# A change to a kernel

A Trainium2 kernel in raw Bass. Each change is traced through the code before it is run; then its result is given, and at the end why.

## The inputs

From the reference program:

~~~python
kernel_name = 'mk_adaln_d1_jaxref_r8_41a9a2'
_drawn_inputs = setup_inputs
def setup_inputs(seed: int=0):
    np.random.seed(seed)
    _w = jnp.asarray
    def _L0_attn_setup():
        import jax, jax.numpy as jnp
        import numpy as np
        NUM_HEADS = 16
        key = jax.random.key(seed)
        k1, k2, k3 = jax.random.split(key, 3)
        B, S, H = (2, 256, 256)
        x = jax.random.normal(k1, (B, S, H), dtype=jnp.float32)
        lim_qkv = (6.0 / (H + 3 * H)) ** 0.5
        lim_out = (6.0 / (H + H)) ** 0.5
        Wqkv = jax.random.uniform(k2, (3 * H, H), jnp.float32, -lim_qkv, lim_qkv)
        bqkv = jnp.zeros((3 * H,), jnp.float32)
        Wout = jax.random.uniform(k3, (H, H), jnp.float32, -lim_out, lim_out)
        bout = jnp.zeros((H,), jnp.float32)
        return {'x': x, 'Wqkv': Wqkv, 'bqkv': bqkv, 'Wout': Wout, 'bout': bout}
    _L0_attn_in = _L0_attn_setup()
    def _L0_ffn_setup():
        import jax, jax.numpy as jnp
        import numpy as np
        E, H, I = (8, 256, 512)
        TOP_K = 1
        B, S = (1, 256)
        key = jax.random.key(seed)
        ks = jax.random.split(key, 7)
        std = 0.02
        return {'hidden_states': jax.random.normal(ks[0], (B, S, H), dtype=jnp.float32), 'router_w': jax.random.normal(ks[1], (E, H), dtype=jnp.float32) * std, 'gate_up_proj': jax.random.normal(ks[2], (E, H, 2 * I), dtype=jnp.float32) * std, 'down_proj': jax.random.normal(ks[3], (E, I, H), dtype=jnp.float32) * std, 'shared_gate_w': jax.random.normal(ks[4], (H, I), dtype=jnp.float32) * std, 'shared_up_w': jax.random.normal(ks[5], (H, I), dtype=jnp.float32) * std, 'shared_down_w': jax.random.normal(ks[6], (I, H), dtype=jnp.float32) * std}
    _L0_ffn_in = _L0_ffn_setup()
    _L0_c = _w((lambda *s: np.random.randn(*s).astype(np.float32) * 0.05)(4, 256))
    _L0_wmod = _w((lambda *s: np.random.randn(*s).astype(np.float32) * 0.05)(256, 6 * 256) * 256 ** (-0.5))
    _d = {'L0_attn_x': _L0_attn_in['x'], 'L0_attn_Wqkv': _L0_attn_in['Wqkv'], 'L0_attn_bqkv': _L0_attn_in['bqkv'], 'L0_attn_Wout': _L0_attn_in['Wout'], 'L0_attn_bout': _L0_attn_in['bout'], 'L0_ffn_router_w': _L0_ffn_in['router_w'], 'L0_ffn_gate_up_proj': _L0_ffn_in['gate_up_proj'], 'L0_ffn_down_proj': _L0_ffn_in['down_proj'], 'L0_ffn_shared_gate_w': _L0_ffn_in['shared_gate_w'], 'L0_ffn_shared_up_w': _L0_ffn_in['shared_up_w'], 'L0_ffn_shared_down_w': _L0_ffn_in['shared_down_w'], 'L0_c': _L0_c, 'L0_wmod': _L0_wmod}
    _x0 = _d['L0_attn_x']
    _d['L0_attn_x'] = jax.random.normal(jax.random.fold_in(jax.random.key(seed), 1), (4, 512, 256), dtype=_x0.dtype)
    del _x0
    return _d
def setup_inputs(seed=0):
    import zlib
    import numpy as np
    out = dict(_drawn_inputs(seed))
    spreads = {'L0_attn_bqkv': (0.0, 0.309), 'L0_attn_bout': (0.0, 0.332)}
    factors = {'L0_ffn_router_w': 8.0,
     'L0_ffn_gate_up_proj': 8.0,
     'L0_ffn_down_proj': 8.0,
     'L0_ffn_shared_gate_w': 8.0,
     'L0_ffn_shared_up_w': 8.0,
     'L0_ffn_shared_down_w': 8.0}
    for name, (base, spread) in spreads.items():
        noise = np.random.default_rng([zlib.crc32(name.encode()), seed]).standard_normal(out[name].shape)
        drawn = base * np.exp(spread * noise) if base else spread * noise
        out[name] = jnp.asarray(drawn.astype(out[name].dtype))
    for name, factor in factors.items():
        out[name] = (out[name] * factor).astype(out[name].dtype)
    return out
~~~

## The kernel

This version passes the check below. Parts that the changes do not touch are left out, as marked.

~~~python
import numpy as np
import concourse.bass as bass
from concourse import mybir
from contextlib import ExitStack
F32, F16, BF16, I32 = mybir.dt.float32, mybir.dt.float16, mybir.dt.bfloat16, mybir.dt.int32
U32 = mybir.dt.uint32
ALU = mybir.AluOpType
ACT = mybir.ActivationFunctionType
AX = mybir.AxisListType
P = 128
B, S, H = 4, 512, 256
NH, HD = 16, 16
E, I = 8, 512
TT = S // P
NT = B * TT
KC = H // P
# ... lines 17 to 21 left out
WX = 2 * WE
OOB = 1 << 20
NEG = -1e30
UNITS = 11
BU = 4 * UNITS
LAG = 3 * UNITS
ONES = float(np.frombuffer(np.float16([1.0, 1.0]).tobytes(), np.float32)[0])
CUM = [4, 8, 10, 11]
STEP = 1024
# ... lines 31 to 37 left out
NG = 4
# ... lines 39 to 46 left out
SIDE = [(13, "max", 0, 1), (4, "v", 1, 0), (5, "stats1", 2, 0), (6, "v", 1, 1),
        (9, "attn", -1, 0), (10, "norm1", 2, 0), (11, "attn", -1, 1),
        (15, "turn", 2, 0), (17, "turn", 2, 1), (19, "out", -1, 0), (21, "out", -1, 1),
        (22, "stats2", -1, 0), (23, "qk", 2, 0), (25, "scale2", -1, 0), (25, "qk", 2, 1), (34, "max", 1, 0),
        (27, "scale2", -1, 1), (29, "scale2", -1, 2), (29, "qk", 2, 2),
        (31, "scale2", -1, 3), (31, "qk", 2, 3),
        (20, "bias", 0, 0), (37, "h2", -1, 0), (39, "h2", -1, 1),
        (42, "route", -1, 0), (2, "expo", -2, 0), (4, "score", -2, 0), (6, "rows", -2, 0), (8, "rows", -2, 1)]
# ... lines 55 to 70 stand in the diff
def build(nc, x, wqkvT, bqkv, bqkc, woutT, bout, rwT, gup, down, sgw, suw, sdw, cT, wmod, out):
    ctx = ExitStack()
    with ctx:
        def sb(name, shape, dt=F32):
            return ctx.enter_context(nc.sbuf_tensor(name, shape, dt))
        def sem(name):
            return ctx.enter_context(nc.semaphore(name))
        qk_d = nc.dram_tensor("qk_d", [2, 2, NH, 3, HD, S], F16).ap()
# ... lines 79 to 82 left out
        W = sb("W", [P, (E + 1) * WX + GAP], F16)
# ... lines 84 to 98 left out
        ident = sb("ident", [P, P])
        ident16 = sb("ident16", [P, P], F16)
        identb = sb("identb", [P, P], BF16)
        maskb = sb("maskb", [P, P], BF16)
# ... lines 103 to 116 left out
        cs = sb("cs", [P, 2, KC, B])
# ... lines 118 to 129 left out
        rw16 = sb("rw16", [P, 2, KC, E], F16)
        lg = sb("lg", [P, NT, E])
        mx = sb("mx", [P, 2, 2, 32])
# ... lines 133 to 138 stand in the diff
        wtop = sb("wtop", [P, NT])
        oh16 = sb("oh16", [P, NT, E], F16)
        cmpc = sb("cmpc", [P, E, NT])
# ... lines 142 to 161 left out
        at = [0]
        def early(cols, dt=F32):
            n = cols * (2 if dt == F32 else 1)
            v = W[:, at[0]:at[0] + n]
            at[0] += n
            return v.bitcast(F32) if dt == F32 else v
# ... lines 168 to 171 left out
        q32 = h32
        bvb = early(H)
        qk16 = early(4 * 2 * S, F16).rearrange("p (a c n) -> p a c n", a=4, c=2)
        qs, ks, v1 = [], [], []
        for _ in range(2):
            qs.append(early(NH * S, F16).rearrange("p (h two n) -> p h two n", two=2, n=S))
# ... lines 178 to 187 stand in the diff
              for j in range(TT)]
        wm = stage[:, :, :].rearrange("p a b -> p (a b)").rearrange("p (k n) -> p k n", k=KC)
        hs = h2T[:, :, :, :].rearrange("p a b c -> p (a b c)").bitcast(F32)
# ... lines 191 to 193 left out
        mraw = hs[0:B, 0:4 * H]
# ... lines 195 to 197 left out
        hT = ffn[:, 4 * I:8 * I].bitcast(F16).rearrange("p (s f n) -> p s f n", s=2, f=FC)
        yo = ffn[:, 8 * I:9 * I].rearrange("p (r n) -> p r n", r=2)
        xT = [h2T[:, 0, n, S:2 * S] for n in range(2)]
        ry = [h2T[:, n // 2, n % 2, 2 * S:3 * S].bitcast(F32) for n in range(YR)]
        rhT = hT.rearrange("p s f n -> p (s f n)").rearrange("p (r s f n) -> p r s f n", r=4, s=2, f=FC)[:, 0:2]
# ... lines 203 to 208 stand in the diff
        s_c = sem("s_c")
        s_wm = sem("s_wm")
        s_wmr = sem("s_wmr")
# ... lines 212 to 217 left out
        s_col = sem("s_col")
        s_zero = sem("s_zero")
        s_mp = sem("s_mp")
        s_mr = sem("s_mr")
# ... lines 222 to 226 left out
        s_wl = sem("s_wl")
# ... lines 228 to 230 left out
        s_xt = sem("s_xt")
        s_h1h = sem("s_h1h")
        s_h32 = sem("s_h32")
# ... lines 234 to 239 stand in the diff
        s_xb = sem("s_xb")
        s_qkw = [[sem(f"s_qkw{r}_{f}") for f in range(2)] for r in range(2)]
        s_stk = [[sem(f"s_stk{r}_{f}") for f in range(2)] for r in range(2)]
        s_s1 = sem("s_s1")
        s_mx = sem("s_mx")
# ... lines 245 to 247 left out
        s_ng = [[sem(f"s_ng{r}_{f}") for f in range(2)] for r in range(2)]
        s_st = sem("s_st")
        s_exp = sem("s_exp")
        s_msk = sem("s_msk")
        s_pv = sem("s_pv")
        s_ote = sem("s_ote")
# ... lines 254 to 314 left out
        s_ry = sem("s_ry")
        s_rye = sem("s_rye")
        s_add = [sem(f"s_add{r}") for r in range(YR)]
# ... lines 318 to 324 stand in the diff
        def released(job, c, k):
            return {"down": (s_ye, TT * c + 2 * (k + 1)),
                    "max": (s_neg, 2 * c + k + 1), "v": (s_v, TT * c + 2 * (k + 1)),
                    "attn": (s_atl, KC * c + k + 1), "turn": (s_h32, KC * c + k + 1),
                    "out": (s_x2, TT * c + 2 * (k + 1)), "qk": (s_q32, 4 * c + k + 1),
# ... lines 330 to 352 left out
        def _(sp):
            sp.dma_start(x_sb[:, 0:TT, :], x[0].rearrange("(t p) n -> p t n", p=P)).then_inc(s_x[0], 16)
            sp.dma_start(cs[:, 0], cT.rearrange("(k p) b -> p k b", p=P)).then_inc(s_c, 16)
            wmod_v = wmod.rearrange("(k p) n -> p k n", p=P)
            sp.dma_start(wm[:, :, 0:2 * H], wmod_v[:, :, 0:2 * H]).then_inc(s_wm, 16)
# ... lines 358 to 361 left out
            sp.dma_start(wm[:, :, 2 * H:6 * H], wmod_v[:, :, 2 * H:6 * H]).then_inc(s_wmr, 16)
# ... lines 363 to 367 left out
            def qk_out(b, f):
                r = b % 2
                for a, j, part in ((0, 0, 0), (0, 2, 0), (1, 0, 2), (1, 1, 2), (0, 1, 1), (1, 2, 3)):
                    if (a, j) == (0, 0):
# ... lines 372 to 378 stand in the diff
                if b == 0 and f == 0:
                    sp.wait_ge(s_zero, 1)
                if b == 1 and f == 0:
                    sp.wait_ge(s_const, 4)
                    sp.wait_ge(s_zero, 2)
                if b >= 2:
                    sp.wait_ge(s_st, BU * (b - 2) + BU // 2 * (f + 1))
                hp = slice(4 * f, 4 * f + 4)
                for par in range(2):
                    for a, dst in ((0, qs[r][:, :, par]), (1, ks[r])):
                        src = qk_d[r, a].rearrange("(h two) j d n -> two (j d) h n", two=2)[par]
                        sp.dma_start(dst[64 * par:64 * par + 3 * HD, hp], src[:, hp]).then_inc(s_stk[r][f], 16)
            def mod_rows(b):
# ... lines 392 to 394 left out
                sp.dma_start(bc[:, r, :], mod_d[b, 0:3 * H].partition_broadcast(P)).then_inc(s_bc[r], 16)
            def maxima_out(b, f):
                sp.wait_ge(s_neg, 2 * b + f + 1)
                sp.dma_start(ng_d[b % 2, f].rearrange("s p q -> p s q"), negm[:, :, :]).then_inc(s_ngw, 16)
            def maxima(b, f):
                r = b % 2
                sp.wait_ge(s_ngw, 16 * (2 * b + f + 1))
                src = ng_d[r, f].rearrange("s (two i t) q -> two s i (t q)", two=2, i=4)
                for par in range(2):
                    sp.dma_start(qs[r][P - 2:P, 4 * f:4 * f + 4, par], src[par]).then_inc(s_ng[r][f], 16)
            def stage_load(k):
                e, u = unit_list[unit(k)]
                if k == 0:
                    sp.wait_ge(s_mp, 1)
                if k >= 3:
                    sp.wait_ge(*low_done(k - 3))
                dst, s = staged(k), s_eld[k % 3]
                if e == E and u < 2:
                    dst = dst.rearrange("p s n -> p (s n)")
                    sp.dma_start(dst[:, 0:I], sgw[u * P:(u + 1) * P, :]).then_inc(s, 16)
                    sp.dma_start(dst[:, I:2 * I], suw[u * P:(u + 1) * P, :]).then_inc(s, 16)
                elif e == E:
                    sp.dma_start(dst, sdw.rearrange("(f p) n -> p f n", p=P)).then_inc(s, 32)
                elif u < 2:
                    sp.dma_start(dst, gu_v[e, u].rearrange("p (s n) -> p s n", s=4)).then_inc(s, 32)
                else:
                    sp.dma_start(dst, dn_v[e]).then_inc(s, 32)
# ... lines 422 to 424 left out
            def halves_in(k):
                e, u = unit_list[unit(k)]
                c = place(e)
                dst = W[:, c:c + WX].rearrange("p (s n) -> p s n", s=2)[:, :, STEP * u:STEP * (u + 1)]
                sp.dma_start(dst, w_d[k]).then_inc(s_wld, 16)
            def rows_out(b):
                sp.wait_ge(s_rows, TT * (b + 1))
                sp.dma_start(h2_d[S * b:S * (b + 1), 0:H].rearrange("(t p) n -> p t n", p=P),
# ... lines 433 to 435 left out
            qk_out(0, 1)
            stacks(0, 1)
# ... lines 438 to 447 stand in the diff
                stage_load(k + 3)
            sp.wait_ge(s_m4, 1)
# ... lines 450 to 509 left out
        def _(po):
            g = nc.gpsimd
            n_po = [0]
            def link(ins):
                n_po[0] += 1
                ins.then_inc(s_po, 1)
                po.wait_ge(s_po, n_po[0])
            link(g.memset(ident[:, :], 0.0))
            link(g.affine_select(out=ident[:, :], in_=ident[:, :], compare_op=ALU.not_equal, fill=1.0,
                                 base=0, pattern=[[-1, P]], channel_multiplier=1))
# ... lines 520 to 534 stand in the diff
                g.memset(ones16[:, :], 1.0)
                g.memset(onesE[:, :], 1.0)
                link(g.memset(tri16[:, :], 1.0))
                g.affine_select(out=tri16[:, :], in_=tri16[:, :], compare_op=ALU.is_ge, fill=0.0,
                                base=-1, pattern=[[1, P]], channel_multiplier=-1)
                g.iota(iw_i[:, :], pattern=[[-1, E]], base=E, channel_multiplier=0)
                g.iota(ij_i[:, :], pattern=[[P, NT]], base=0, channel_multiplier=0)
                g.iota(il_i[:, :], pattern=[[1, P]], base=0, channel_multiplier=0)
                g.iota(id_i[:, :], pattern=[[P, NT]], base=1, channel_multiplier=1)
                link(g.iota(it_i[:, :], pattern=[[1, RT]], base=0, channel_multiplier=0))
                g.tensor_copy(iw[:, :], iw_i[:, :])
                g.tensor_copy(ij[:, :], ij_i[:, :])
                g.tensor_copy(il[:, :], il_i[:, :])
                g.tensor_copy(idp[:, :], id_i[:, :])
                link(g.tensor_copy(it[:, :], it_i[:, :]))
                g.tensor_scalar(itp[:, :], it[:, :], float(P), 0.0, ALU.mult, ALU.add).then_inc(s_const, 1)
# ... lines 551 to 555 left out
            def modulation_rows(part):
                if part == 0:
                    po.wait_ge(s_mr, 2)
                    g.tensor_copy(m4[:, H:2 * H], mraw[:, H:2 * H])
                    g.tensor_scalar(m4[:, 2 * H:3 * H], mraw[:, 2 * H:3 * H], 1.0, 0.0, ALU.add, ALU.add)
                gate = slice(3 * H * part, 3 * H * part + H)
                sign, size = m4t[:, 0:H], m4t[:, H:2 * H]
                link(g.tensor_scalar(sign, mraw[:, gate], 0.0, 2.0, ALU.is_ge, ALU.mult))
                link(g.tensor_scalar(sign, sign, -1.0, 0.0, ALU.add, ALU.add))
                link(g.tensor_tensor(size, mraw[:, gate], sign, ALU.mult))
                link(g.tensor_scalar(size, size, 0.25, 0.0, ALU.max, ALU.add))
                i = g.tensor_tensor(m4[:, gate], sign, size, ALU.mult)
                if part == 0:
                    link(i)
                else:
                    i.then_inc(s_m4, 1)
                    po.wait_ge(s_m4, 1)
            def h_low(b, k):
                po.wait_ge(s_h32, KC * b + k + 1)
                if b and k == 0:
                    po.wait_ge(s_qkv, 6 * b)
# ... lines 577 to 586 stand in the diff
                if b == 0:
                    po.wait_ge(s_bias, 48)
                link(g.tensor_tensor(bga, boutb, bc[:, b % 2, 0:H], ALU.mult))
                for t in range(TT):
                    i = g.tensor_tensor(x_sb[:, TT * b + t], x_sb[:, TT * b + t], bga, ALU.add)
                link(i)
                g.tensor_copy(ve1[0:1, 0:1], ve1[0:1, 0:1]).then_inc(s_xb, 1)
            def mask(G, j):
                po.wait_ge(s_exp, UNITS * G + CUM[j])
# ... lines 596 to 598 left out
            def modulate2(b, t):
                po.wait_ge(s_hm, TT * b + t + 1)
                link(g.tensor_tensor(h2f[:, t], h2f[:, t], bc[:, b % 2, 2 * H:3 * H], ALU.mult))
                g.tensor_tensor(h2f[:, t], h2f[:, t], bc[:, b % 2, H:2 * H], ALU.add).then_inc(s_h2, 1)
            def rows(b, t):
                n = TT * b + t
                po.wait_ge(s_srow, b + 1)
                if b and t == 0:
# ... lines 607 to 617 stand in the diff
                        more_constants()
                    if b < 0 and n in (30, 36):
                        modulation_rows(n == 36)
                    if b >= 0 and n % UNITS + 1 in CUM:
                        mask(NG * b + n // UNITS, CUM.index(n % UNITS + 1))
# ... lines 623 to 654 left out
            for r in range(RT):
                po.wait_ge(s_rye, r + 1)
                g.indirect_dma_start(out.rearrange("b s n -> (b s) n"),
                                     bass.IndirectOffsetOnAxis(ap=sidx[:, r:r + 1].bitcast(U32), axis=0),
                                     ry[r % YR], None, bounds_check=B * S - 1, oob_is_err=False,
                                     compute_op=ALU.add).then_inc(s_add[r % YR], 16)
# ... lines 661 to 665 left out
        def _(ac):
            a = nc.scalar
            ac.wait_ge(s_c, 16)
            a.activation(cs[:, 1], cs[:, 0], ACT.Silu).then_inc(s_sc, 1)
            ac.wait_ge(s_wq, 16)
            a.activation(wq16[:, 0], wq_s, ACT.Copy, scale=WS).then_inc(s_wh, 1)
            def other_high():
                ac.wait_ge(s_wo, 32)
                a.activation(wo16[:, 0], wo_s, ACT.Copy, scale=WS).then_inc(s_wh, 1)
                a.activation(rw16[:, 0], rw_s[:, :, :], ACT.Copy, scale=WS).then_inc(s_wh, 1)
            def h_parts(b, k):
                ac.wait_ge(s_xt, KC * b + k + 1)
                if b == 0 and k == 0:
                    ac.wait_ge(s_col, 1)
                if b and k == 0:
                    ac.wait_ge(s_qkv, 6 * b)
                    ac.wait_ge(s_ql, 4 * b)
                for dst, s in ((h1[:, 0, k], s_h1h), (h32[:, k], s_h32)):
                    a.activation(dst, side_bank("turn", b, k)[:, :], ACT.Identity, bias=sac[:, k, b:b + 1],
# ... lines 685 to 698 stand in the diff
            def exps(N):
                G, n = N // UNITS, N % UNITS
                j, i, m = KU[n]
                w = S - P * j
                ac.wait_ge(s_st, N + 1)
                if i == 0 and G:
                    ac.wait_ge(s_pv, 4 * (G - 1) + j + 1)
                a.activation(PT[j][:, i:i + m, :],
                             t_bank(N)[:, 0:m * w].rearrange("p (i n) -> p i n", i=m),
                             ACT.Exp).then_inc(s_exp, 1)
            def outs(G):
                ac.wait_ge(s_pv, 4 * G + 4)
                if G >= 2:
                    ac.wait_ge(s_rt, G - 1)
                a.activation(OTs[:, G % 2], OTb[:, :], ACT.Copy).then_inc(s_ote, 1)
            def attn_high(b, k):
# ... lines 715 to 717 left out
                a.activation(aT[:, 0, k], side_bank("attn", b, k)[:, :], ACT.Copy).then_inc(s_ath, 1)
            def h2_high(b, k):
                ac.wait_ge(s_ht, 2 * b + k + 1)
                a.activation(h2T[:, 0, k, S * b:S * (b + 1)], side_bank("h2", b, k)[:, :], ACT.Copy).then_inc(s_hta, 1)
# ... lines 722 to 725 left out
            def rows_in_high(r):
# ... lines 727 to 729 left out
                a.activation(xT[r % 2][:, 0:H], T0[:, 0:H], ACT.Copy).then_inc(s_rxh, 1)
            def rows(b):
                ac.wait_ge(s_h2w, 16 * b)
                for t in range(TT):
                    n = TT * b + t
                    a.activation(h2s[:, t], h2f[:, t], ACT.Copy, scale=srow[:, n:n + 1]).then_inc(s_rows3, 1)
                ac.wait_ge(s_rows3, TT)
                ac.dma_start(h2_d[S * b:S * (b + 1), 0:H].rearrange("(t p) n -> p t n", p=P), h2s).then_inc(s_h2w, 16)
            def split_high(k):
# ... lines 739 to 742 left out
                if n == 0:
                    ac.wait_ge(s_v, NT)
                    ac.wait_ge(s_qkw[1][0], 16 * 12)
                    ac.wait_ge(s_qkw[1][1], 16 * 12)
                elif n == 6:
                    ac.wait_ge(s_pv, 16 * (B - 1))
                a.activation(split_part(k, 0), staged(k), ACT.Copy, scale=WS).then_inc(s_eh, 1)
# ... lines 750 to 758 left out
            def hidden_high(n):
                ac.wait_ge(s_hid, n + 1)
                if n >= FC and n % FC == 0:
                    ac.wait_ge(s_y, TT * (n // FC))
                a.activation(hT[:, 0, n % FC], hid[:, n % 2], ACT.Copy).then_inc(s_hh, 1)
            h_parts(0, 0)
# ... lines 765 to 780 stand in the diff
                        if job == "turn":
                            h_parts(c, k)
                        elif job == "qk":
                            qk_parts(c, k)
                        elif job == "attn":
# ... lines 786 to 822 left out
            def routed_high(r):
# ... lines 824 to 826 left out
                a.activation(rhT[:, r % 2, 0].rearrange("p f n -> p (f n)"), T1[:, :],
                             ACT.Copy).then_inc(s_rhh, 1)
# ... lines 829 to 839 left out
        def _(ve):
            v = nc.vector
            n_dv = [0]
            def link(ins):
                n_dv[0] += 1
                ins.then_inc(s_dv, 1)
                ve.wait_ge(s_dv, n_dv[0])
            def stats1(b):
# ... lines 848 to 854 left out
            def norm1(b):
# ... lines 856 to 859 left out
                for t in range(TT):
                    n = TT * b + t
                    v.tensor_scalar(xn[:, t], x_sb[:, n], mv1[:, n, 0:1], rs1[:, n:n + 1],
                                    ALU.subtract, ALU.mult).then_inc(s_xn, 1)
            def v_out(b, k):
                ve.wait_ge(s_qkv, 6 * b + 5 + k)
                if k == 0 and b < 2:
                    ve.wait_ge(s_const, 3 + b)
                if k == 0 and b >= 2:
                    ve.wait_ge(s_pv, 16 * (b - 1))
                for t in (2 * k, 2 * k + 1):
                    dst = v1[b % 2][:, NH * 17 * t:NH * 17 * (t + 1)].rearrange("p (h d) -> p h d", d=17)
                    src = M1[:, H * (t % 2):H * (t % 2 + 1)].rearrange("p (h d) -> p h d", d=HD)
                    v.scalar_tensor_tensor(dst[:, :, 0:HD], src, 1.0 / WS,
                                           bvb.rearrange("p (h d) -> p h d", d=HD),
                                           ALU.mult, ALU.add).then_inc(s_v, 1)
            def modulation_columns():
# ... lines 877 to 881 left out
                v.tensor_scalar(bqk[:, 0:2], bqk[:, 0:2], 0.25, None, ALU.mult).then_inc(s_col, 1)
            def low_qkv():
                ve.wait_ge(s_wh, 1)
                v.scalar_tensor_tensor(wq16[:, 1], wq_s, WS, wq16[:, 0], ALU.mult,
                                       ALU.subtract).then_inc(s_wl, 1)
            def low_others():
                ve.wait_ge(s_wh, 3)
                v.scalar_tensor_tensor(wo16[:, 1], wo_s, WS, wo16[:, 0], ALU.mult, ALU.subtract)
                v.scalar_tensor_tensor(rw16[:, 1], rw_s[:, :, :], WS, rw16[:, 0], ALU.mult,
                                       ALU.subtract).then_inc(s_wl, 1)
            def maxima(N):
                b, gr = N // BU, N % BU // UNITS
                t, i, m = QU[N % UNITS]
                w = P * (t + 1)
                par, hp0 = group_heads(gr)
                ve.wait_ge(s_s1, N + 1)
# ... lines 898 to 904 stand in the diff
                if b or f:
                    ve.wait_ge(s_ngw, 16 * (2 * b + f))
                link(v.tensor_scalar(negm[:, 0], M1[0:32, 0:P], -1.0, None, ALU.mult))
                v.scalar_tensor_tensor(negm[:, 1], M1[0:32, 0:P], -1.0, negm[:, 0], ALU.mult,
                                       ALU.subtract).then_inc(s_neg, 1)
            def normalise(G):
                b, gr = G // NG, G % NG
                ve.wait_ge(s_rt, G + 1)
# ... lines 913 to 917 left out
                par, hp0 = group_heads(gr)
                dst = an.rearrange("p t (h two d) -> p two t h d", two=2, d=HD)[:, par, :, hp0:hp0 + 4]
                v.tensor_tensor(dst, src[:, :, :, 0:HD], r.unsqueeze(3).to_broadcast([P, TT, 4, HD]),
                                ALU.mult).then_inc(s_nrm, 1)
            def attn_low(b, k):
# ... lines 923 to 925 left out
                v.tensor_tensor(aT[:, 1, k], side_bank("attn", b, k)[:, :], aT[:, 0, k],
                                ALU.subtract).then_inc(s_atl, 1)
            def residual(b, k):
                for t in (2 * k, 2 * k + 1):
# ... lines 930 to 939 left out
                    v.tensor_tensor(x_sb[:, n], x_sb[:, n], o1[:, t], ALU.add).then_inc(s_x2, 1)
# ... lines 941 to 948 left out
            def scale2(b, t):
# ... lines 950 to 952 left out
                v.tensor_scalar(h2f[:, t], x_sb[:, n], mv2[:, n, 0:1], rs2[:, n:n + 1],
                                ALU.subtract, ALU.mult).then_inc(s_hm, 1)
# ... lines 955 to 984 left out
            def split_low(k):
                ve.wait_ge(s_eh, k + 1)
                v.scalar_tensor_tensor(split_part(k, 1), staged(k), WS, split_part(k, 0), ALU.mult,
                                       ALU.subtract).then_inc(s_el, 1)
            def hidden(n):
# ... lines 990 to 999 left out
                v.scalar_tensor_tensor(hid[:, n % 2], up_banks(n)[1][:, :], scale, g32[:, n % 2],
                                       ALU.mult, ALU.mult).then_inc(s_hid, 1)
            def hidden_low(n):
# ... lines 1003 to 1006 left out
                v.tensor_tensor(hT[:, 1, n % FC], hid[:, n % 2], hT[:, 0, n % FC], ALU.subtract).then_inc(s_hl, 1)
            def add_shared(n):
                ve.wait_ge(s_ye, n + 1)
                v.tensor_tensor(x_sb[:, n], x_sb[:, n], yo[:, n % 2], ALU.add).then_inc(s_x3, 1)
            def rows_in_low(r):
                ve.wait_ge(s_rxh, r + 1)
                v.tensor_tensor(xT[r % 2][:, H:2 * H], T0[:, 0:H], xT[r % 2][:, 0:H], ALU.subtract).then_inc(s_rxe, 1)
            def shared_out(b, half):
                for t in (2 * half, 2 * half + 1):
                    n = TT * b + t
                    if b < DEEP:
                        y = M1[:, H * (t % 2):H * (t % 2 + 1)]
                        ve.wait_ge(s_y, TT * b + 2 * half + 2)
                    else:
                        y = [T2, OTb][half][:, H * (t % 2):H * (t % 2 + 1)]
                        ve.wait_ge(s_y, TT * b + 2 * half + 2)
                    if n == 0:
                        ve.wait_ge(s_gbb, 16)
                    if n >= 2:
                        ve.wait_ge(s_x3, n - 1)
                    v.scalar_tensor_tensor(yo[:, n % 2], y, 1.0 / WS, gbb[:, b],
# ... lines 1028 to 1040 stand in the diff
                    if 0 <= BU * b + n + LAG < BU * B:
# ... lines 1042 to 1047 stand in the diff
                        if job == "max":
                            negate(c, k)
                        elif job == "v":
                            v_out(c, k)
                        elif job == "stats1":
                            stats1(c)
# ... lines 1054 to 1079 left out
            def route():
                ve.wait_ge(s_top, B)
                ve.wait_ge(s_const, 5)
# ... lines 1083 to 1173 left out
            def routed_low(r):
                ve.wait_ge(s_rhh, r + 1)
                v.tensor_tensor(rhT[:, r % 2, 1].rearrange("p f n -> p (f n)"), T1[:, :],
                                rhT[:, r % 2, 0].rearrange("p f n -> p (f n)"), ALU.subtract).then_inc(s_rhl, 1)
            def routed_out(r):
# ... lines 1179 to 1181 left out
                v.scalar_tensor_tensor(ry[r % YR], [T2, OTb][r % 2][:, 0:H], 1.0 / WS, rowg[:, r % RG, H:2 * H],
                                       ALU.mult, ALU.mult).then_inc(s_rye, 1)
            shared_out(B - 1, 0)
            shared_out(B - 1, 1)
            for r in range(RT + 1):
# ... lines 1187 to 1192 left out
                if r < RT:
# ... lines 1194 to 1197 left out
                    v.scalar_tensor_tensor(hid[:, r % 2], [S1, M1][r % 2][:, :], 1.0 / WS,
                                           g32[:, r % 2], ALU.mult, ALU.mult).then_inc(s_rhid, 1)
            routed_out(RT - 1)
        @block.tensor
        def _(pe):
            t_ = nc.tensor
# ... lines 1204 to 1208 left out
            def modulation_columns():
                pe.wait_ge(s_sc, 1)
                pe.wait_ge(s_wm, 16)
                for c in range(4):
                    for k in range(KC):
# ... lines 1214 to 1226 stand in the diff
                    pe.wait_ge(*released(*last_job[-1]))
                last_job.append((job, c, k))
            def turn(b, k):
                pe.wait_ge(s_xn, TT * (b + 1))
                for t in range(TT):
                    i = t_.transpose(side_bank("turn", b, k)[:, P * t:P * (t + 1)], xn[:, t, P * k:P * (k + 1)], ident[:, :])
                i.then_inc(s_xt, 1)
            def project_qk(b, u):
                pe.wait_ge(s_wl, 1)
                pe.wait_ge(s_h1l, KC * (b + 1))
                c = H * (u % 2) + P * (u // 2)
                split_mm(side_bank("qk", b, u)[:, :], [(wq16[:, 0, k, c:c + P], wq16[:, 1, k, c:c + P], h1[:, 0, k], h1[:, 1, k])
                                    for k in range(KC)]).then_inc(s_qkv, 1)
            def project_v(b, half):
                for t in (2 * half, 2 * half + 1):
                    sl = slice(P * t, P * (t + 1))
                    i = split_mm(M1[:, H * (t % 2):H * (t % 2 + 1)],
# ... lines 1244 to 1265 stand in the diff
                              ks[r][0:P - 2, hp, 0:w], start=(i == 0), stop=False, skip_group_check=True)
                t_.matmul(bk[:, 0:m * w].rearrange("p (i n) -> p i n", i=m)[:, :, w - P:w], identb[:, :],
                          maskb[:, :].unsqueeze(1).to_broadcast([P, m, P]), start=False, stop=True,
                          skip_group_check=True).then_inc(s_s1, 1)
            def max_turn(b, f):
                pe.wait_ge(s_mx, BU * b + BU // 2 * (f + 1))
                t_.transpose(M1[0:32, 0:P], mx[:, b % 2, f], ident[:, :]).then_inc(s_mt, 1)
            def scores_t(N):
                b, gr = N // BU, N % BU // UNITS
                j, i0, m = KU[N % UNITS]
                r = b % 2
                par, hp0 = group_heads(gr)
                if N % (BU // 2) == 0:
# ... lines 1279 to 1287 stand in the diff
                for i in range(m):
                    hp = hp0 + i0 + i
                    q = t_.matmul(t_bank(N)[:, w * i:w * (i + 1)], ks[r][:, hp, P * j:P * (j + 1)],
                                  qs[r][:, hp, par, P * j:S], start=True, stop=True)
                q.then_inc(s_st, 1)
            def values(G, j):
# ... lines 1294 to 1301 stand in the diff
                    h = 2 * (hp0 + i) + par
                    c = 17 * (NH * j + h)
                    q = t_.matmul(OTb[32 * i:32 * i + 32, P * j:S], v1[b % 2][:, c:c + 32], PT[j][:, i],
                                  start=(j == 0), stop=(j == TT - 1), tile_position=(0, 32 * i),
                                  skip_group_check=True)
                q.then_inc(s_pv, 1)
            def turn_out(G):
                pe.wait_ge(s_ote, G + 1)
                if G:
                    pe.wait_ge(s_nrm, G)
# ... lines 1312 to 1314 left out
            def attn_turn(b, k):
                pe.wait_ge(s_nrm, NG * (b + 1))
                if b == B - 1:
                    pe.wait_ge(s_exp, BU * B)
# ... lines 1319 to 1322 left out
            def output(b, half):
                pe.wait_ge(s_atl, KC * (b + 1))
                if b == 0:
                    pe.wait_ge(s_wl, 2)
# ... lines 1327 to 1351 left out
            def shared_up(n):
# ... lines 1353 to 1355 left out
                if n == 0:
                    pe.wait_ge(*low_done(BOUNCED + 2))
                    pe.wait_ge(s_mx, BU * B)
# ... lines 1359 to 1369 left out
            def shared_down(b, half):
                pe.wait_ge(s_hl, FC * (b + 1))
                if b == DEEP:
                    pe.wait_ge(s_x2, TT * (B - 1) + 2 * (half + 1))
                elif b > DEEP:
                    pe.wait_ge(s_ye, TT * (b - 1) + 2 * (half + 1))
# ... lines 1376 to 1380 left out
            pe.wait_ge(s_const, 1)
            modulation_columns()
            for k in range(KC):
                turn(0, k)
            pe.wait_ge(s_h32, KC)
# ... lines 1386 to 1399 stand in the diff
                        values(G - 1, 3)
                    if n % UNITS == 6 and G > 0:
                        turn_out(G - 1)
                    if n % UNITS == 8 and b >= 0:
                        values(G, 0)
# ... lines 1405 to 1432 left out
            def ranks():
# ... lines 1434 to 1437 left out
                for t in range(NT - 1):
                    m = NT - 1 - t
                    t_.matmul(rank[:, E * (t + 1):].rearrange("p (t e) -> p t e", t=m), ones16[:, :],
                              oh16[:, t:t + 1, :].to_broadcast([P, m, E]), start=False, stop=(t == NT - 2),
                              skip_group_check=True)
# ... lines 1443 to 1557 left out
~~~

## The check

Each version is built for the chip and then run in the instruction-level simulator with its race detector on. The run must end, and the outputs must be finite and agree with the reference within bounds. A version can fail by a data race, a semaphore race, a deadlock, NaN or inf, wrong values, a read of memory that it has not written, or a refusal by the build. The simulator fills memory that was never written with NaN and refuses most reads of bytes that still belong to an earlier tile.

## Change 1, to the kernel above

~~~diff
--- before.py
+++ after.py
@@ -55,16 +55,19 @@
 LAST = [(12, "up", 0, 0), (15, "hidden", 0, 0), (16, "up", 0, 1), (20, "hidden", 0, 1), (21, "up", 0, 2),
         (25, "hidden", 0, 2), (26, "up", 0, 3), (30, "hidden", 0, 3), (33, "down", 0, 0),
         (35, "down", 0, 1)]
-SPLITS = {-1: {18: 0, 26: 1},
+SPLITS = {-1: {24: 0, 36: 1},
           0: {4: 2, 9: 3, 14: 4, 19: 5, 23: 6},
           1: {2: 7, 6: 8, 10: 9, 15: 10, 19: 11, 23: 12},
           2: {2: 13, 7: 14, 14: 15, 19: 16, 22: 17, 28: 18, 33: 19, 38: 20},
           3: {5: 21, 8: 22, 14: 23, 18: 24, 23: 25, 28: 26}}
 FIRST = [(2, 4, 7), (7, 10, 13), (13, 15, 18)]
+HEAD = [(12, "stats1", 1, 0), (16, "v", 0, 0), (17, "norm1", 1, 0), (18, "v", 0, 1), (20, "turn", 1, 0),
+        (22, "turn", 1, 1), (26, "qk", 1, 0), (28, "qk", 1, 1), (31, "qk", 1, 2), (33, "qk", 1, 3),
+        (34, "max", 0, 0)]
 def side_jobs(b, n):
-    early = 6 if b < 0 else 0
-    jobs = [(job, b + d, part) for at, job, d, part in SIDE
-            if at - (min(early, at - 2) if d == 2 else 0) == n and 0 <= b + d < B]
+    if b < 0:
+        return [(job, c, part) for at, job, c, part in HEAD if at == n]
+    jobs = [(job, b + d, part) for at, job, d, part in SIDE if at == n and 0 <= b + d < B]
     if b == B - 1:
         jobs += [(job, c, part) for at, job, c, part in LAST if at == n]
     return jobs
@@ -133,6 +136,8 @@
         mx_v = mx[:, :, :, :].rearrange("p r f (two i t) -> p r f two i t", two=2, i=4)
         negm = sb("negm", [32, 2, P], F16)
         rec = sb("rec", [P, 2, NH])
+        pick4 = sb("pick4", [P, 4, 2])
+        pick = sb("pick", [P, 2])
         top = sb("top", [P, NT])
         oh = sb("oh", [P, NT, E])
         ohw = sb("ohw", [P, NT, E])
@@ -178,10 +183,14 @@
             ks.append(early(NH // 2 * S, F16).rearrange("p (h n) -> p h n", n=S))
             v1.append(early(TT * NH * 17 + 16))
         wo16 = early(2 * KC * H, F16).rearrange("p (s k n) -> p s k n", s=2, k=KC)
+        bc = early(2 * 3 * H).rearrange("p (r n) -> p r n", r=2)
+        first = at[0]
         OTs = early(2 * S).rearrange("p (r n) -> p r n", r=2)
         an = early(TT * H).rearrange("p (t n) -> p t n", t=TT)
         aT = early(2 * KC * S, F16).rearrange("p (s k n) -> p s k n", s=2, k=KC)
-        bc = early(2 * 3 * H).rearrange("p (r n) -> p r n", r=2)
+        at[0] = first
+        qk0 = early(4 * 2 * S, F16).rearrange("p (a c n) -> p a c n", a=4, c=2)
+        qz = early(4 * 2 * S, F16).rearrange("p (c f two n) -> p c f two n", c=2, f=2, two=2)
         assert at[0] <= (E + 1) * WX
         pt_at = [0, 4 * 512, 4 * 896, 4 * 1152]
         PT = [probs[:, pt_at[j]:pt_at[j] + 4 * (S - P * j)].rearrange("p (i n) -> p i n", i=4)
@@ -203,6 +212,12 @@
         bank = [ctx.enter_context(nc.psum_tensor(f"bank{i}", [P, 512], F32)) for i in range(8)]
         S0, S1, T0, T1, T2, OTb, M0, M1 = bank
         SB = [S0, S1, T2]
+        def s_bank(N):
+            return [S0, S1, T2, OTb][N % 4] if N < LAG else [T2, S0, S1][N % 3]
+        def before(N):
+            return max((n + 1 for n in range(max(N - 4, 0), N) if s_bank(n) is s_bank(N)), default=0)
+        def qk_halves(b):
+            return qk16 if b else qk0
         def t_bank(N):
             return [T0, T1][N % 2] if N < BU * B - LAG else [T0, T1, T2][N % 3]
         s_const = sem("s_const")
@@ -234,6 +249,8 @@
         s_h1l = sem("s_h1l")
         s_qkv = sem("s_qkv")
         s_qh = sem("s_qh")
+        s_pick = sem("s_pick")
+        s_qz = sem("s_qz")
         s_q32 = sem("s_q32")
         s_ql = sem("s_ql")
         s_v = sem("s_v")
@@ -318,7 +335,7 @@
         QU, KU = query_units(), key_units()
         def side_bank(job, c, k):
             tail = {"attn": [T0, T1], "out": [T2, OTb], "h2": [T0, T1], "route": [T0]}
-            head = {"turn": [M1, M0], "qk": [M1, M0, S0, S1]}
+            head = {"turn": [M1, M0], "qk": [M1, M0, T0, T1]}
             if c == 0 and job in head:
                 return head[job][k]
             return tail[job][k] if c == B - 1 and job in tail else M1
@@ -372,7 +389,7 @@
                         sp.wait_ge(s_qh, 4 * b + 2 * (f + 1))
                     if (a, j) == (0, 1):
                         sp.wait_ge(s_ql, 4 * b + 2 * (f + 1))
-                    sp.dma_start(qk_d[r, a, 8 * f:8 * f + 8, j], qk16[:, part, f]).then_inc(s_qkw[r][f], 16)
+                    sp.dma_start(qk_d[r, a, 8 * f:8 * f + 8, j], qk_halves(b)[:, part, f]).then_inc(s_qkw[r][f], 16)
             def stacks(b, f):
                 r = b % 2
                 sp.wait_ge(s_qkw[r][f], 16 * 6 * (b // 2 + 1))
@@ -438,10 +455,10 @@
             for k in range(3):
                 stage_load(k)
             qk_out(1, 0)
+            maxima_out(0, 0)
+            maxima(0, 0)
             stacks(1, 0)
             qk_out(1, 1)
-            maxima_out(0, 0)
-            maxima(0, 0)
             stacks(1, 1)
             for k in range(2):
                 halves_out(k)
@@ -520,15 +537,15 @@
             g.tensor_copy(ident16[:, :], ident[:, :])
             g.memset(neghalf[:, :], -0.5).then_inc(s_const, 1)
             po.wait_ge(s_const, 1)
-            def constants():
+            def mask_constants():
                 link(g.tensor_copy(identb[:, :], ident[:, :]))
                 link(g.memset(maskb[:, :], 0.0))
                 g.affine_select(out=maskb[:, :], in_=maskb[:, :], compare_op=ALU.is_ge, fill=NEG,
                                 base=0, pattern=[[-1, P]], channel_multiplier=1).then_inc(s_const, 1)
                 po.wait_ge(s_const, 2)
+            def more_constants():
                 g.memset(v1[0], 1.0).then_inc(s_const, 1)
                 po.wait_ge(s_const, 3)
-            def more_constants():
                 link(g.memset(v1[1], 1.0))
                 g.memset(qs[1].rearrange("p h two n -> p (h two n)").bitcast(F32), 0.0).then_inc(s_const, 1)
                 po.wait_ge(s_const, 4)
@@ -577,10 +594,11 @@
                 g.tensor_tensor(h1[:, 1, k], h32[:, k], h1[:, 0, k], ALU.subtract).then_inc(s_h1l, 1)
             def qk_low(b, u):
                 po.wait_ge(s_q32, 4 * b + u + 1)
-                if b and u % 2 == 0:
+                if b >= 2 and u % 2 == 0:
                     po.wait_ge(s_qkw[(b - 1) % 2][u // 2], 16 * 6 * ((b - 1) // 2 + 1))
-                g.tensor_tensor(qk16[:, 2 * (u % 2) + 1, u // 2], q32[:, u % 2],
-                                qk16[:, 2 * (u % 2), u // 2], ALU.subtract).then_inc(s_ql, 1)
+                half = qk_halves(b)
+                g.tensor_tensor(half[:, 2 * (u % 2) + 1, u // 2], q32[:, u % 2],
+                                half[:, 2 * (u % 2), u // 2], ALU.subtract).then_inc(s_ql, 1)
             def bias_x(b):
                 po.wait_ge(s_bc[b % 2], 16 * (b // 2 + 1))
                 po.wait_ge(s_xn, TT * (b + 1))
@@ -607,11 +625,11 @@
                     po.wait_ge(s_h2w, 16 * b)
                 g.tensor_scalar(h2s[:, t], h2f[:, t], srow[:, n:n + 1], 0.0, ALU.mult, ALU.add).then_inc(s_rows, 1)
             rstd(ve1, mv1, rs1, 0, s_mv, s_rstd)
+            mask_constants()
             h_low(0, 0)
             h_low(0, 1)
             for u in range(4):
                 qk_low(0, u)
-            constants()
             for b in range(-1, B):
                 for n in range(BU):
                     if b < 0 and n == 12:
@@ -685,14 +703,14 @@
                                  scale=cac[:, k, b:b + 1]).then_inc(s, 1)
             def qk_parts(b, u):
                 ac.wait_ge(s_qkv, 6 * b + u + 1)
-                if b and u % 2 == 0:
+                if b >= 2 and u % 2 == 0:
                     ac.wait_ge(s_qkw[(b - 1) % 2][u // 2], 16 * 6 * ((b - 1) // 2 + 1))
                 if u >= 2:
                     ac.wait_ge(s_ql, 4 * b + u - 1)
                 else:
                     ac.wait_ge(s_h1l, KC * (b + 1))
                 isk = u % 2
-                for dst, s in ((qk16[:, 2 * isk, u // 2], s_qh), (q32[:, u % 2], s_q32)):
+                for dst, s in ((qk_halves(b)[:, 2 * isk, u // 2], s_qh), (q32[:, u % 2], s_q32)):
                     a.activation(dst, side_bank("qk", b, u)[:, :], ACT.Identity,
                                  bias=bqk[:, 2 * isk + u // 2:2 * isk + u // 2 + 1],
                                  scale=1.0 / WS if isk else 0.25 / WS).then_inc(s, 1)
@@ -765,16 +783,19 @@
             h_parts(0, 1)
             for u in range(4):
                 qk_parts(0, u)
-            ac.wait_ge(s_mp, 1)
-            ac.wait_ge(s_wl, 1)
-            for c, bk in enumerate((T0, T1)):
-                a.activation(mraw[:, 512 * c:512 * (c + 1)], bk[0:B, :], ACT.Copy).then_inc(s_mr, 1)
-            other_high()
+            def modulation_rows():
+                ac.wait_ge(s_mp, 1)
+                ac.wait_ge(s_wl, 1)
+                for c, bk in enumerate((T0, T1)):
+                    a.activation(mraw[:, 512 * c:512 * (c + 1)], bk[0:B, :], ACT.Copy).then_inc(s_mr, 1)
             for b in range(-1, B):
                 for n in range(BU):
                     G = NG * b + n // UNITS
                     if b >= 0:
                         exps(BU * b + n)
+                    if b < 0 and n == 15:
+                        modulation_rows()
+                        other_high()
                     if n % UNITS == 4 and G > 0:
                         outs(G - 1)
                     for job, c, k in side_jobs(b, n):
@@ -898,7 +919,7 @@
                 if N % BU == 0 and b >= 2:
                     ve.wait_ge(s_mt, 2 * (b - 1))
                 v.tensor_reduce(mx_v[:, b % 2, hp0 // 4, par, i:i + m, t],
-                                SB[N % 3][:, 0:m * w].rearrange("p (i n) -> p i n", i=m),
+                                s_bank(N)[:, 0:m * w].rearrange("p (i n) -> p i n", i=m),
                                 AX.X, ALU.max).then_inc(s_mx, 1)
             def negate(b, f):
                 ve.wait_ge(s_mt, 2 * b + f + 1)
@@ -1028,13 +1049,29 @@
                                            ALU.mult, ALU.mult).then_inc(s_ye, 1)
                 for t in (2 * half, 2 * half + 1):
                     add_shared(TT * b + t)
+            def parity_columns():
+                ve.wait_ge(s_const, 1)
+                link(v.tensor_reduce(pick4[:, :, :], ident[:, :].rearrange("p (j two d) -> p j two d", two=2, d=HD),
+                                     AX.X, ALU.add))
+                v.tensor_reduce(pick[:, :], pick4[:, :, :].rearrange("p j two -> p two j"), AX.X,
+                                ALU.add).then_inc(s_pick, 1)
+            def query_parity(f, c):
+                ve.wait_ge(*((s_ql, 2 * f + 1) if c else (s_qh, 2 * f + 1)))
+                for par in range(2):
+                    v.tensor_scalar(qz[:, c, f, par], qk0[:, c, f], pick[:, par:par + 1], None,
+                                    ALU.mult).then_inc(s_qz, 1)
             stats1(0)
+            parity_columns()
             norm1(0)
             modulation_columns()
             low_qkv()
             v.memset(qs[0].rearrange("p h two n -> p (h two n)").bitcast(F32), 0.0)
-            for r in range(2):
-                v.memset(ks[r].rearrange("p h n -> p (h n)").bitcast(F32), ONES).then_inc(s_zero, 1)
+            ve.wait_ge(s_pick, 1)
+            query_parity(0, 0)
+            v.memset(ks[0].rearrange("p h n -> p (h n)").bitcast(F32), ONES).then_inc(s_zero, 1)
+            query_parity(0, 1)
+            for c in range(2):
+                query_parity(1, c)
             for b in range(-1, B):
                 for n in range(BU):
                     G = NG * b + n // UNITS
@@ -1042,6 +1079,8 @@
                         maxima(BU * b + n + LAG)
                     if n % UNITS == 7 and G > 0:
                         normalise(G - 1)
+                    if b < 0 and n == 14:
+                        v.memset(ks[1].rearrange("p h n -> p (h n)").bitcast(F32), ONES).then_inc(s_zero, 1)
                     if b < 0 and n == 22:
                         low_others()
                     for job, c, k in side_jobs(b, n):
@@ -1214,13 +1253,14 @@
                         i = t_.matmul(T2[:, 4 * c:4 * c + 4], wm[:, k, P * c:P * (c + 1)], cs[:, 1, k],
                                       start=(k == 0), stop=(k == KC - 1))
                 i.then_inc(s_mc, 1)
-            def modulation_rows():
+            def modulation_rows(c):
                 pe.wait_ge(s_wmr, 16)
-                for c, bk in enumerate((T0, T1)):
-                    for k in range(KC):
-                        i = t_.matmul(bk[0:B, :], cs[:, 1, k], wm[:, k, 512 * (c + 1):512 * (c + 2)],
-                                      start=(k == 0), stop=(k == KC - 1))
-                i.then_inc(s_mp, 1)
+                pe.wait_ge(s_q32, 4)
+                for k in range(KC):
+                    i = t_.matmul([T0, T1][c][0:B, :], cs[:, 1, k], wm[:, k, 512 * (c + 1):512 * (c + 2)],
+                                  start=(k == 0), stop=(k == KC - 1))
+                if c == 1:
+                    i.then_inc(s_mp, 1)
             last_job = []
             def take_bank(job, c, k):
                 if last_job:
@@ -1244,22 +1284,42 @@
                                  [(h1[:, 0, k, sl], h1[:, 1, k, sl], wq16[:, 0, k, 2 * H:3 * H],
                                    wq16[:, 1, k, 2 * H:3 * H]) for k in range(KC)])
                 i.then_inc(s_qkv, 1)
+            def scores_apart(pair):
+                gr = pair[0] // UNITS
+                par, f = gr % 2, gr // 2
+                t, _, m = QU[pair[0] % UNITS]
+                w = P * (t + 1)
+                if pair[0] == 0:
+                    pe.wait_ge(s_const, 2)
+                    pe.wait_ge(s_col, 1)
+                if pair[0] % (2 * UNITS) == 0:
+                    pe.wait_ge(s_qz, 4 * f + 4)
+                    pe.wait_ge(s_ql, 2 * f + 2)
+                if max(before(N) for N in pair):
+                    pe.wait_ge(s_mx, max(before(N) for N in pair))
+                for i in range(m):
+                    c = slice(w * i, w * (i + 1))
+                    for N in pair:
+                        t_.matmul(s_bank(N)[:, w * (i + 1) - P:w * (i + 1)], identb[:, :], maskb[:, :],
+                                  start=(i == 0), stop=False, skip_group_check=True)
+                    for p, (cq, ck) in enumerate(((0, 0), (0, 1), (1, 0))):
+                        for N in pair:
+                            j = 32 * (QU[N % UNITS][1] + i)
+                            q = t_.matmul(s_bank(N)[:, c], qz[j:j + 32, cq, f, par, P * t:w],
+                                          qk0[j:j + 32, 2 + ck, f, 0:w], start=False,
+                                          stop=(p == 2 and i == m - 1), skip_group_check=True)
+                            if p == 2 and i == m - 1:
+                                q.then_inc(s_s1, 1)
             def scores(N):
                 b, gr = N // BU, N % BU // UNITS
                 t, i0, m = QU[N % UNITS]
                 r = b % 2
                 par, hp0 = group_heads(gr)
-                if N % (BU // 2) == 0:
+                if N == LAG or (b and N % (BU // 2) == 0):
                     pe.wait_ge(s_stk[r][gr // 2], 16 * 4 * (b // 2 + 1))
-                if N == 0:
-                    pe.wait_ge(s_const, 2)
-                    pe.wait_ge(s_q32, 4)
-                if N == 2:
-                    pe.wait_ge(s_col, 1)
-                if N >= 3:
-                    pe.wait_ge(s_mx, N - 2)
+                pe.wait_ge(s_mx, before(N))
                 w = P * (t + 1)
-                bk = SB[N % 3]
+                bk = s_bank(N)
                 for i in range(m):
                     hp = hp0 + i0 + i
                     t_.matmul(bk[:, w * i:w * (i + 1)], qs[r][0:P - 2, hp, par, P * t:w],
@@ -1279,9 +1339,10 @@
                     pe.wait_ge(s_ng[r][gr // 2], 16 * 2 * (b // 2 + 1))
                 if N == 0:
                     pe.wait_ge(s_mr, 2)
-                before = [n for n in range(max(N - 3, 0), N) if t_bank(n) is t_bank(N)]
-                if before:
-                    pe.wait_ge(s_exp, before[-1] + 1)
+                    pe.wait_ge(s_stk[0][0], 16 * 4)
+                used = [n for n in range(max(N - 3, 0), N) if t_bank(n) is t_bank(N)]
+                if used:
+                    pe.wait_ge(s_exp, used[-1] + 1)
                 if t_bank(N) is T2:
                     pe.wait_ge(s_mx, BU * B)
                 w = S - P * j
@@ -1294,8 +1355,8 @@
                 b, gr = G // NG, G % NG
                 if gr == 0 and j == 0:
                     pe.wait_ge(s_v, TT * (b + 1))
-                if j == 0 and G:
-                    pe.wait_ge(s_ote, G)
+                if j == 0:
+                    pe.wait_ge(*((s_ote, G) if G else (s_mx, LAG)))
                 pe.wait_ge(s_msk, 4 * G + j + 1)
                 par, hp0 = group_heads(gr)
                 for i in range(4):
@@ -1386,14 +1447,21 @@
             for u in range(4):
                 project_qk(0, u)
             last_job.append(("qk", 0, 0))
-            modulation_rows()
             for b in range(-1, B):
                 for n in range(BU):
                     G = NG * b + n // UNITS
                     if b >= 0:
                         scores_t(BU * b + n)
-                    if 0 <= BU * b + n + LAG < BU * B:
-                        scores(BU * b + n + LAG)
+                    N = BU * b + n + LAG
+                    if 0 <= N < LAG:
+                        if N % UNITS == 0:
+                            scores_apart([N])
+                        elif N % UNITS % 2:
+                            scores_apart([N, N + 1])
+                    elif LAG <= N < BU * B:
+                        scores(N)
+                    if b < 0 and n in (12, 14):
+                        modulation_rows(n == 14)
                     if n % UNITS == 1 and G > 0:
                         values(G - 1, 2)
                     if n % UNITS == 3 and G > 0:
~~~

### Trace

1. Hunks in order.
- `SPLITS[-1]` moves to n=24, 36. `HEAD` replaces the b<0 jobs.
- New SBUF tensors `pick4`, `pick`.
- `bc` moves below `OTs`. `qk0`, `qz` alias `OTs`/`an`/`aT`.
- `s_bank` uses four banks for N<33, then [T2,S0,S1]. `before` and `qk_halves` are new, as are semaphores `s_pick`, `s_qz`.
- Head qk banks become M1, M0, T0, T1.
- SP: `maxima_out(0,0)` and `maxima(0,0)` precede `stacks(1,0)`.
- Pool: `mask_constants` is early; the `v1[0]` memset moves to n=12.
- `qk_low`/`qk_parts` wait on `s_qkw` only for b>=2.
- ACT: `modulation_rows`, `other_high` move to n=15.
- DVE: parity work is added; `ks[1]` memset moves to n=14.
- PE: `scores_apart`, modulation rows at n=12, 14, and new waits in `scores`, `scores_t`, `values`.

2. Does `HEAD` lose a job? Old b=-1 jobs with 0<=c were v 0 (two), stats1, norm1, turn (two), qk (four) for batch 1, and max 0 part 0. All eleven are listed. The `s_qkv` order stays qk0 (4), v (5,6), batch 1, which fits `6 * b + 5 + k`.

3. Is the arithmetic the same? `qk_out` stacks q as parts 0,1,0 and k as 2,2,3: hi·hi, lo·hi, hi·lo. The pairs (0,0),(0,1),(1,0) give the same three products. `pick[p,par]` sums ident columns with (col//16)%2==par, so it is 1 exactly on that parity. Rows 32i..32i+31 hold heads 2i and 2i+1 of half f; the other parity is zero in `qz`. `pick` is a legal [P,1] scalar. Existing stack indexing (`s_stk[r][gr // 2]`, `hp0 // 4`) agrees with f=gr//2; the body of `group_heads` is left out, so par=gr%2 is unconfirmed.

4. Written bits: the i=0 mask matmul has `start=True`, clears the whole bank and writes w-128..w. The product matmul then overwrites 0..w-128 and adds on the mask columns. For i=1 the mask columns have clear bits and are overwritten first. Within a bank nothing clears again. The PSUM rule is kept.

5. Can different row tiles hit one bank together? The Trainium skill's PSUM page names that a collision. By the CUM-like unit split, N=0 has m=4 in S0 with tiles 0,32,64,96. Between tile 0 and tile 32 stands the i=1 mask, an `identb` matmul over all 128 rows, which shares row groups with both. Inside the p loop, the pair alternates: N=3 to OTb from rows 0, N=4 to S0 from rows 32. Different tiles have different banks there, and each bank keeps one tile until the next full-array matmul.

6. Inputs of the first scores: N=0 waits `s_qz` 4, `s_ql` 2. DVE increments two for (0,0), two for (0,1), then reaches 8 for f=1. `s_ql` 2 means k-low of f=0, whose Pool instruction waited `s_q32` 2, behind the k-high activation. At N=22: `s_qz` 8, `s_ql` 4. `s_const` 2 covers `maskb`. `s_col` 1 at N=0 covers T2 before N=2.

7. Bank reuse by hand. N=4 (S0): before=1. Pair [5,6]: S1, T2, needs `s_mx` 3. N=32: S0, needs 29. N=33 (T2): last user 30, needs 31. N=34 (S0): last user 32, needs 33. N=35 (S1): last user 29 lies outside the range of four, so the wait is 0; but PE already waited for 33 at N=34. N=36 (T2): needs 34. A middle trip N=100 needs 98. OTb's last user is 31, and `values(0,0)` waits `s_mx` 33. The last scores are covered by the tail's `BU * B` waits.

8. T0/T1: head qk parts 2,3 are read by ACT; modulation rows wait `s_q32` 4. `scores_t(0)` waits `s_mr` 2. Part 1 at n=14 increments `s_mp` after both, in PE order.

9. Deadlock? PE reaches n=14 needing `s_mx` 1 for pair [3,4]; DVE gives it at n=11. DVE before the loop waits on `s_qh`, `s_ql`, fed by ACT and Pool before their loops; Pool runs `mask_constants` with no foreign wait. ACT n=15 waits `s_mp` from PE n=14. DVE n=22 waits `s_wh` 3, given at ACT n=15. DVE maxima(5) at n=16 needs the pair [5,6], issued by PE before `v`. `v_out(0,0)` waits `s_const` 3, from Pool n=12. PE n=34 `max_turn` waits `s_mx` 22; DVE did N=21 at n=32.

10. SP: `stage_load(0)` waits `s_mp` (n=14), `qk_out(1,0)` waits `s_ql` 6 (n about 28), `maxima_out(0,0)` waits `s_neg` 1 (n=34), `stacks(1,0)` waits `s_zero` 2 (n=14) and `s_const` 4. Nothing before n=34 needs `stacks(1,*)`; it is first needed at N=44, b=0 n=11. `scores_t(0)` needs `s_ng`, which is now issued sooner.

11. Aliases: `outs(0)` writes `OTs` over `qk0` after `s_pv` 4. Are the DMA reads of `qk0` finished? `scores_t(0)` waits `s_stk[0][0]`, and `scores(33)` at b=0 n=0 waits `s_stk[0][1]`, each behind all six `s_qkw` transfers. `values(0,3)` comes later on PE. `scores_apart` reads precede `s_mx` 33. DVE reads precede `s_qz` 8. `an` and `aT` are written later still.

12. Removed waits for b=1: batch 0 used `qk0`, so `qk16` is fresh. For b=2 the wait names `s_qkw[1]` at 96, batch 1's reads.

13. Stacks: `ks[0]` ones come before `s_zero` 1, the first stack write. `scores_t` reads rows 126 and 127 behind `s_ng`; `scores` reads only 0:126.

14. Space: the overlay grows by 8192-6144 = 2048 fp16 columns, guarded by an assert. Visible parts sum to 512+4096+26784+1024+3072+8192 = 43680. If WE is 3072, the limit is 55296, leaving 11616 for the lines left out (`h1`, `h32` and others, near 9216). It likely fits.

15. Does moved `bc` meet expert weights? It now sits 6144 columns lower, where `OTs` and `an` used to be. `modulate2` reads it late. `place(e)` and the waits ahead of `halves_in` are left out, so whether the weight write over those columns waits for it cannot be closed.

16. Weighing: the riskiest new access is `OTs` over `qk0`, closed by `pe.wait_ge(s_stk[r][gr // 2], ...)` at N=LAG. Row-tile collisions are held off by the mask matmuls. The open place is `bc` against late weight writes, which would be a data race. No printed line shows a fault, so a pass is expected.

Verdict before the run: it passes the check (chance of passing: 75 in 100).

### Result

The version failed with a data race.

~~~text
PsumBankConflict: PSUM bank conflict (core 0): PE WRITE(bank0) and the earlier PE WRITE(bank0) both use PSUM bank 0, partitions 0-31, and nothing orders them: the earlier instruction is PE instruction #44 and engine PE is only synchronized with PE instructions through #28. PSUM collision: two Tensor Engine matmuls from different row tiles (stationary operands at SBUF partitions 0 and 32, tiling mode 32x128) write the same PSUM bank quadrant (partitions 0-127 and 0-127) without ordering. The PE array runs different row tiles of one tiling mode concurrently; on trn2 this is NRT error 1004 (PSUM_COLLISION) at 4 or more fp32 columns per matmul and silently wrong sums at 1-2 columns.
Prior Instruction I-3355 :  PE Matmult out=[dt.float32@bank0_set:[[512, 128], [1, 128]]] in=[dt.float16@W_set+48960:[[65536, 32], [1, 128]], dt.float16@W_set+53056:[[65536, 32], [1, 128]]] start_tensor_calc=False stop_tensor_calc=False tile_size=(32, 128) tile_position=(0, 0) 
Current Instruction I-3357 :  PE Matmult out=[dt.float32@bank0_set+128:[[512, 128], [1, 128]]] in=[dt.float16@W_set+2146112:[[65536, 32], [1, 128]], dt.float16@W_set+2148160:[[65536, 32], [1, 128]]] start_tensor_calc=False stop_tensor_calc=False tile_size=(32, 128) tile_position=(32, 0) 
~~~

## Trying a fix

Two matmuls of different row tiles write bank 0. The prior one, PE instruction #44 (I-3355), is the last product of head 0 of N=0: rows 0-31, columns 0-127 of `S0`. The current one, I-3357, is head 1's first product: rows 32-63, columns 128-255. PE is synchronized only through #28. `j = 32 * (QU[N % UNITS][1] + i)` moves the tile while `s_bank(N)` stays. Step 5 took the mask matmul between them, I-3356, for an order; the check does not count it as one. Disjoint columns do not help. The same slip stands wherever `m` exceeds 1, likely the `m=2` pairs. A repair can complete each head's products before the next head writes that bank. A PE semaphore between heads does so and keeps the pair's separate banks running together; more banks are not free.

~~~diff
--- before.py
+++ after.py
@@ -252,4 +252,5 @@
         s_pick = sem("s_pick")
         s_qz = sem("s_qz")
+        s_apart = sem("s_apart")
         s_q32 = sem("s_q32")
         s_ql = sem("s_ql")
@@ -1285,4 +1286,5 @@
                                    wq16[:, 1, k, 2 * H:3 * H]) for k in range(KC)])
                 i.then_inc(s_qkv, 1)
+            n_apart = [0]
             def scores_apart(pair):
                 gr = pair[0] // UNITS
@@ -1300,4 +1302,7 @@
                 for i in range(m):
                     c = slice(w * i, w * (i + 1))
+                    if i:
+                        n_apart[0] += len(pair)
+                        pe.wait_ge(s_apart, n_apart[0])
                     for N in pair:
                         t_.matmul(s_bank(N)[:, w * (i + 1) - P:w * (i + 1)], identb[:, :], maskb[:, :],
@@ -1309,6 +1314,6 @@
                                           qk0[j:j + 32, 2 + ck, f, 0:w], start=False,
                                           stop=(p == 2 and i == m - 1), skip_group_check=True)
-                            if p == 2 and i == m - 1:
-                                q.then_inc(s_s1, 1)
+                            if p == 2:
+                                q.then_inc(s_s1 if i == m - 1 else s_apart, 1)
             def scores(N):
                 b, gr = N // BU, N % BU // UNITS
~~~

Every bank's last product of a head now raises `s_apart`, and PE waits for all of them before the next head's mask and products. The last head still raises `s_s1` once per N, and bank reuse still waits on `s_mx`. Each wait counts only increments already issued by PE, so it cannot deadlock. One more semaphore is a small risk. The larger one is a hidden fault, such as moved `bc` against late weight writes. Chance of passing: 76 in 100.

The patched version failed with a data race.

~~~text
RaceCondition: Single-core race (core 0)
WRITE(W) without proper synchronization with prior op READ(W) which is DVE instruction #448, but this WRITE is only synchronized with DVE instructions through #441. The current op is SDMA packets on HWDGE queue of SP (qSPDynamicHW) engines 0,1,2,3,4,5,6,7,8,9,10,11,12,13,14,15 (#188 on engine 0).
Prior Instruction I-2808 : DVE TensorScalarPtr wait:S[s_o]>=16 out=[dt.float32@rowg_set+2560:[[4096, 128], [1, 256]]] in=[dt.float32@bank5_set:[[512, 128], [1, 256]], 0.015625, dt.float32@W_set+22688:[[32768, 128], [1, 256]]] op0=AluOpType.mult reverse0=False op1=AluOpType.mult reverse1=False apply_transpose=False is_tensor_scalar_addr=False is_scalar_tensor_tensor=True is_tensor_tensor_scan=False negate_second_output=False  update:S[s_dv]++1
[cut]
~~~

### A second try, on top of the first

The bank 0 conflict is gone; a fault that it hid now shows. SP's packets (#188 on engine 0) write `W` synchronized with DVE only through #441, while DVE #448 (I-2808) still reads float32 column 22688, float16 column 45376. The first message put `first` at 46912, so `bc` starts at 43840 and its row 1 at 45376: the output gate, likely read in `residual`. The message is cut before the destination; likely a `halves_in` timed for `OTs` and `an`, which stood there. The moved `bc` line set it off. The waits are left out, so `bc` is best returned to 49984. `qk0` and `qz`'s high half exactly fill the 6144 columns of `OTs`, `an` and `aT`; the low half stays at 53056.

~~~diff
--- before.py
+++ after.py
@@ -184,12 +184,15 @@
             v1.append(early(TT * NH * 17 + 16))
         wo16 = early(2 * KC * H, F16).rearrange("p (s k n) -> p s k n", s=2, k=KC)
-        bc = early(2 * 3 * H).rearrange("p (r n) -> p r n", r=2)
         first = at[0]
         OTs = early(2 * S).rearrange("p (r n) -> p r n", r=2)
         an = early(TT * H).rearrange("p (t n) -> p t n", t=TT)
         aT = early(2 * KC * S, F16).rearrange("p (s k n) -> p s k n", s=2, k=KC)
+        bc = early(2 * 3 * H).rearrange("p (r n) -> p r n", r=2)
+        past_bc = at[0]
         at[0] = first
         qk0 = early(4 * 2 * S, F16).rearrange("p (a c n) -> p a c n", a=4, c=2)
-        qz = early(4 * 2 * S, F16).rearrange("p (c f two n) -> p c f two n", c=2, f=2, two=2)
+        qz = [early(2 * 2 * S, F16).rearrange("p (f two n) -> p f two n", f=2, two=2)]
+        at[0] = past_bc
+        qz.append(early(2 * 2 * S, F16).rearrange("p (f two n) -> p f two n", f=2, two=2))
         assert at[0] <= (E + 1) * WX
         pt_at = [0, 4 * 512, 4 * 896, 4 * 1152]
@@ -1060,5 +1063,5 @@
                 ve.wait_ge(*((s_ql, 2 * f + 1) if c else (s_qh, 2 * f + 1)))
                 for par in range(2):
-                    v.tensor_scalar(qz[:, c, f, par], qk0[:, c, f], pick[:, par:par + 1], None,
+                    v.tensor_scalar(qz[c][:, f, par], qk0[:, c, f], pick[:, par:par + 1], None,
                                     ALU.mult).then_inc(s_qz, 1)
             stats1(0)
@@ -1311,5 +1314,5 @@
                         for N in pair:
                             j = 32 * (QU[N % UNITS][1] + i)
-                            q = t_.matmul(s_bank(N)[:, c], qz[j:j + 32, cq, f, par, P * t:w],
+                            q = t_.matmul(s_bank(N)[:, c], qz[cq][j:j + 32, f, par, P * t:w],
                                           qk0[j:j + 32, 2 + ck, f, 0:w], start=False,
                                           stop=(p == 2 and i == m - 1), skip_group_check=True)
~~~

`bc` is back at columns 49984 to 53056, overlapped by no other early tile, so the late weight loads meet the layout for which their waits were written. `qk0` still lies over `OTs` and `an`, and `qz`'s high half over `aT`, whose order step 11 closed. The low half keeps its address, and the total stays 55104 of 55296. What remains is a fault later than this read, which is less likely with the late layout restored. Chance of passing: 88 in 100.

The patched version passed the check.

The pass confirms both repairs together; the patched version was not run on a chip. The new wait puts an order where the check found none, and `bc` is back at its old columns. Given up are PE's running on between heads and the move of `bc`. That SP's write is a `halves_in`, that the read is in `residual`, and how the two are timed remain guesses, since those lines are left out. "more banks are not free" is false at N=0: `S1`, `T2` and `OTb` then hold nothing unread.

## Why change 1 failed

The first rule is in the message and on the Trainium skill's PSUM page: different row tiles of one tiling mode may not write one bank × quadrant at once, and software must order them. Before the change no such order was needed, since `scores` read rows `0:P - 2` for every head and so never changed its row tile. Matmuls complete in program order, so a wait on a head's last products is real ordering.

On a chip, adjacent row tiles of one mode in one bank × quadrant do raise error 1004 at 4 or more fp32 columns per matmul. Whether a full-array matmul between them keeps them apart was not run on a chip, so harm is unclear.

The second rule is that a write over bytes must be ordered after every earlier read of whatever tile lies there. Moving a tile inside `W` puts it under waits made for other tiles. Before the change the columns that `bc` moved to, 43840 to 46912, held `OTs` and the first half of `an` but none of `aT`, and `bc` lay from 49984.

The trace in hindsight. Step 5 went wrong. It found the hazard and closed it with "Between tile 0 and tile 32 stands the i=1 mask, an `identb` matmul over all 128 rows, which shares row groups with both." It assumed that an intervening full-array matmul orders its neighbours. The skill pages have matmuls start and end in order, with row tiles starting about 4 ns apart, and ask software to synchronise row tiles in a shared bank. The printed `for i in range(m)` had no wait inside. Step 16 repeated the error by saying the collisions "are held off by the mask matmuls", and its "No printed line shows a fault" is false for the same loop.

Step 14 miscounted the visible parts. `v1.append(early(TT * NH * 17 + 16))` takes the default F32, so each `v1` is 2208 columns and not 1104; the stacks take 28992 and not 26784, and the total is 45888 and not 43680. With `qk0` at 46912, the visible parts before it sum to 37696, which leaves 9216 unseen, as the step guessed. The end is then 55104, only 192 columns under the assumed 55296.

Step 15 asked the right question about the moved `bc` and left it open, and step 16 named a data race there; the second run showed a race on `bc`'s columns. An open place like that can be closed by putting the tile back where its waits were written for it, as the patched version does.

To carry over. When matmuls of one tiling mode move between row tiles while writing one PSUM bank × quadrant, look for a wait or an explicit drain that holds the later tile until the earlier tile's matmul has completed. The check does not count a full-array matmul in between as that ordering. When a change moves a tile inside a shared buffer, check each later write over its new columns for a wait on the tile's last read, and the tile's own first write for a wait on the last read of what lay there.
